# A change to a kernel

A Trainium2 kernel in raw Bass for eight cores. Each change is traced through the code before it is run; then its result is given, and at the end why.

## The inputs

From the reference program:

~~~python
kernel_name = 'mk_seq_postln_d1_jaxref_2048_4cf0e2'
def setup_inputs(seed: int = 0):
    np.random.seed(seed)
    _w = jnp.asarray
    def _L0_attn_setup():
        import jax, jax.numpy as jnp
        import numpy as np
        DIM = 2048
        H = 16
        KV = 4
        D = DIM // H
        G = H // KV
        ROPE_MAX = 2048
        def _rope_cache():
            inv_freq = 1.0 / 10000.0 ** (jnp.arange(0, D, 2, dtype=jnp.float32) / D)
            t = jnp.arange(ROPE_MAX, dtype=jnp.float32)
            freqs = jnp.einsum('i,j->ij', t, inv_freq)
            emb = jnp.concatenate([freqs, freqs], axis=-1)
            return (jnp.cos(emb)[None, None], jnp.sin(emb)[None, None])
        def _rotate_half(x):
            x1, x2 = jnp.split(x, 2, axis=-1)
            return jnp.concatenate([-x2, x1], axis=-1)
        key = jax.random.key(seed)
        ks = jax.random.split(key, 9)
        s = 0.02
        return {'x': jax.random.normal(ks[0], (2, 2048, DIM), dtype=jnp.float32), 'wq': jax.random.normal(ks[1], (DIM, DIM), dtype=jnp.float32) * s, 'bq': jax.random.normal(ks[2], (DIM,), dtype=jnp.float32) * s, 'wk': jax.random.normal(ks[3], (D * KV, DIM), dtype=jnp.float32) * s, 'bk': jax.random.normal(ks[4], (D * KV,), dtype=jnp.float32) * s, 'wv': jax.random.normal(ks[5], (D * KV, DIM), dtype=jnp.float32) * s, 'bv': jax.random.normal(ks[6], (D * KV,), dtype=jnp.float32) * s, 'wo': jax.random.normal(ks[7], (DIM, DIM), dtype=jnp.float32) * s, 'bo': jax.random.normal(ks[8], (DIM,), dtype=jnp.float32) * s}
    _L0_attn_in = _L0_attn_setup()
    def _L0_ffn_setup():
        import jax, jax.numpy as jnp
        import numpy as np
        QMAX = 127.0
        EPS = 1e-08
        def _quant_dequant(v, axis):
            scale = jnp.max(jnp.abs(v), axis=axis, keepdims=True) / QMAX
            scale = jnp.maximum(scale, EPS)
            q = jnp.clip(jnp.round(v / scale), -QMAX, QMAX)
            return q * scale
        def _ste(v, axis):
            return v + jax.lax.stop_gradient(_quant_dequant(v, axis) - v)
        key = jax.random.key(seed)
        k1, k2, k3 = jax.random.split(key, 3)
        H, I = (2048, 5632)
        x = jax.random.normal(k1, (4, 2048, H), dtype=jnp.float32)
        w_gate_up = jax.random.normal(k2, (2 * I, H), dtype=jnp.float32) * H ** (-0.5)
        w_down = jax.random.normal(k3, (H, I), dtype=jnp.float32) * I ** (-0.5)
        return {'x': x, 'w_gate_up': w_gate_up, 'w_down': w_down}
    _L0_ffn_in = _L0_ffn_setup()
    _d = {
        "L0_attn_x": _L0_attn_in["x"],
        "L0_attn_wq": _L0_attn_in["wq"],
        "L0_attn_bq": _L0_attn_in["bq"],
        "L0_attn_wk": _L0_attn_in["wk"],
        "L0_attn_bk": _L0_attn_in["bk"],
        "L0_attn_wv": _L0_attn_in["wv"],
        "L0_attn_bv": _L0_attn_in["bv"],
        "L0_attn_wo": _L0_attn_in["wo"],
        "L0_attn_bo": _L0_attn_in["bo"],
        "L0_ffn_w_gate_up": _L0_ffn_in["w_gate_up"],
        "L0_ffn_w_down": _L0_ffn_in["w_down"],
    }
    _x0 = _d["L0_attn_x"]
    _d["L0_attn_x"] = jax.random.normal(jax.random.fold_in(jax.random.key(seed), 1), (4, 4096, 2048), dtype=_x0.dtype)
    del _x0
    return _d
~~~

## The kernel

This version passes the check below. Parts that the changes do not touch are left out, as marked.

~~~python
import contextlib
import numpy as np
import ml_dtypes
import concourse.bass as bass
import concourse.mybir as mybir
from concourse.bass_utils import run_bass_kernel_spmd
F32 = mybir.dt.float32
BF16 = mybir.dt.bfloat16
F16 = mybir.dt.float16
I32 = mybir.dt.int32
AF = mybir.ActivationFunctionType
ALU = mybir.AluOpType
AX = mybir.AxisListType
BF = ml_dtypes.bfloat16
class Cfg:
    def __init__(self):
        self.S, self.C, self.I, self.H, self.KV, self.TG = (4096, 2048, 5632,
                                                            16, 4, 1024)
        self.T = self.S // 2
        self.D = 128
        self.NC = self.C // 128
        self.NS = self.S // 128
# ... lines 23 to 28 left out
def host_consts(cfg):
    D, H, G, TG = cfg.D, cfg.H, cfg.G, cfg.TG
    half = D // 2
    inv_freq = 1.0 / 10000.0 ** (np.arange(0, D, 2, dtype=np.float64) / D)
    rts = np.zeros((D, H, D), dtype=np.float64)
    for h in range(H):
# ... lines 35 to 37 left out
        R = np.diag(cos)
# ... lines 39 to 49 left out
def host_beta(cfg, core_half):
    NG, NS, T = cfg.NG, cfg.NS, cfg.T
    beta = np.zeros((128, NG * NS), dtype=np.float32)
    for g in range(NG):
        for j in range(NS):
            if j >= NS // 2:
                beta[:, g * NS + j] = float(core_half)
            elif j < g * cfg.NMIX:
                beta[:, g * NS + j] = 1.0
    return beta
class Sem:
    __slots__ = ("h", "n", "name", "log_seen")
    def __init__(self, es, nc, name):
        self.h = es.enter_context(nc.semaphore(name))
        self.n = 0
        self.name = name
        self.log_seen = 0
    def will(self, k=1):
        self.n += k
        assert self.n < 2 ** 31
        return self.n
class Prog:
    ENGS = ("sync", "tensor", "vector", "scalar", "gpsimd")
    def __init__(self):
        self.ops = {e: [] for e in self.ENGS}
    def op(self, eng, meth, *args, waits=(), inc=None, **kw):
        tot = None
        if inc is not None:
            tot = inc[0].will(inc[1])
        self.ops[eng].append((meth, args, kw, tuple(waits), inc))
        return tot
    def wait(self, eng, sem, val):
        if val > 0:
            self.ops[eng].append(("__wait__", (sem, val), {}, (), None))
    def sem_inc(self, eng, sem, k=1):
        tot = sem.will(k)
        self.ops[eng].append(("__inc__", (sem, k), {}, (), None))
        return tot
# ... lines 88 to 113 left out
    def _fx(fix, s, v):
        if fix is None:
            return v
        m = fix.get(s.name)
        return v if m is None else m["map"].get(v, v)
def _build(cfg, collect=None, fix=None):
    nc = bass.Bass("TRN2", target_bir_lowering=False)
    S, T, C, I, H, KV, HD, TG = (cfg.S, cfg.T, cfg.C, cfg.I, cfg.H, cfg.KV,
# ... lines 122 to 124 left out
    KVD = KV * HD
# ... lines 126 to 150 left out
    P = Prog()
    es = contextlib.ExitStack()
    with es:
        _s = lambda nm: Sem(es, nc, nm)
        pe, ve, ac, gp, bar = (_s("pe"), _s("ve"), _s("ac"), _s("gp"),
                               _s("bar"))
        def V(meth, *a, w=(), **k):
            return (ve, P.op("vector", meth, *a, waits=w, inc=(ve, 1), **k))
        def A(out, in_, func, w=(), **k):
            k.setdefault("bias", 0.0)
            k.setdefault("scale", 1.0)
            return (ac, P.op("scalar", "activation", out, in_, func, waits=w,
                             inc=(ac, 1), **k))
        def M(meth, *a, w=(), last=False, **k):
            n = P.op("tensor", meth, *a, waits=w,
                     inc=(pe, 1) if last else None, **k)
            return (pe, n) if last else None
        def GO(meth, *a, w=(), **k):
            return (gp, P.op("gpsimd", meth, *a, waits=w, inc=(gp, 1), **k))
        def D(sem, out, in_, w=()):
            return (sem, P.op("sync", "dma_start", out=out, in_=in_, waits=w,
                              inc=(sem, 16)))
        def GD(sem, out, in_, w=()):
            return (sem, P.op("gpsimd", "dma_start", out=out, in_=in_,
                              waits=w, inc=(sem, 16)))
        def barrier():
            for eng in Prog.ENGS:
                P.sem_inc(eng, bar, 1)
            t = bar.n
            for eng in Prog.ENGS:
                P.wait(eng, bar, t)
        def bcast3(ap, n):
            return bass.AP(ap.tensor, ap.offset,
                           [[ap.ap[0][0], 128], [0, n], [1, ap.ap[-1][1]]])
        BASE = 16512
        R2 = 65536
        CO = 131072
        R3 = CO + 4960
        def at(name, off, cols, dtp):
            return nc.alloc_sbuf_tensor_at(name, [128, cols], dtp,
                                           offset=BASE + off)
        co = [CO]
        def const(name, cols, dtp, size):
            t = at(name, co[0], cols, dtp)
            co[0] += (cols * size + 31) // 32 * 32
            assert co[0] <= R3
            return t
# ... lines 198 to 221 left out
        pS = [nc.alloc_psum_tensor(f"pS{i}", [128, 1024], F32)
              for i in range(2)]
        pV = nc.alloc_psum_tensor("pV", [128, 1024], F32)
        pM = nc.alloc_psum_tensor("pM", [128, 1024], F32)
        half = lambda t, i: t[:, i * 512:(i + 1) * 512]
# ... lines 227 to 265 left out
        hst = [at(f"hst{i}", R3 + 68608 + i * 2048, 512, F32)
               for i in range(4)]
# ... lines 268 to 293 left out
        def stage(src, cast_eng, dst, w=()):
            nonlocal sc_n
            i = sc_n % 3
            sc_n += 1
            ld = D(lst[i], stg[i][:], src,
                   w=[st_free[i]] if i in st_free else ())
            if cast_eng == "v":
                t = V("tensor_copy", dst, stg[i][:], w=[ld] + list(w))
            else:
                t = A(dst, stg[i][:], AF.Identity, w=[ld] + list(w))
            st_free[i] = t
            return t
        hblk = [4, 5, 6, 7, 0, 1, 2, 3]
        x_t, wk_t, wv_t, kv_done = {}, {}, {}, {}
        def load_x(o, cc):
            x_t[o, cc] = stage(
                xb_d[hblk[o], cc], "v",
                xo[:, (o % 4) * 8192 + cc * 2048:
                   (o % 4) * 8192 + (cc + 1) * 2048],
                w=[kv_done[o - 4]] if o >= 4 else ())
# ... lines 314 to 331 left out
        n_id = D(ldr, idf16[:], idh_d)
        wq_ld, wq_free = {}, {}
        def load_wq(n):
            if n < NG * H:
                wq_ld[n] = GD(lwq[n % 2], wqb[n % 2][:], wq_d[n % H],
                              w=[wq_free[n - 2]] if n >= 2 else
                              [kv_done[7] if n else kv_done[1]])
        banks = [half(pS[0], 0), half(pS[0], 1), half(pS[1], 0),
                 half(pS[1], 1), half(pV, 0), half(pV, 1)]
        bfree = [[] for _ in range(6)]
        bn = 0
        m_free = {0: [], 1: []}
# ... lines 344 to 346 left out
        def xs(o, c, a, b):
            s = (o % 4) * 8192 + c * 512
            return xo[:, s + a:s + b]
# ... lines 350 to 362 left out
        def v_mm(o, tt, b, cs):
            tok = None
            for c in cs:
                w = []
                if c % 4 == 0:
                    w = [x_t[o, c // 4], wv_t[c // 4]]
                if c == 0:
                    w += bfree[b]
                tok = M("matmul", banks[b], xs(o, c, tt * 128, tt * 128 + 128),
                        wvb[:, c * KVD:(c + 1) * KVD], start=(c == 0),
                        stop=(c == NC - 1), w=w, last=(c == NC - 1))
            return tok
        def k_ev(o, kv, b, tok):
            ks = k_fm[:, kv * S + hblk[o] * 512:kv * S + (hblk[o] + 1) * 512]
            t = A(ks, banks[b], AF.Identity, bias=bk[:, kv:kv + 1],
                  w=[tok, n_c])
            bfree[b] = [t]
            kq[o, kv] = t
        def k_sq(o, kv):
            i = kv % 2
            ks = k_fm[:, kv * S + hblk[o] * 512:kv * S + (hblk[o] + 1) * 512]
            kq[o, kv] = GO("tensor_tensor", sq[:, i * 512:(i + 1) * 512], ks,
                           ks, ALU.mult, w=[kq[o, kv]] + sq_free[i])
        def k_max(o, kv):
            nonlocal kmx_t
            i = kv % 2
            tok = M("matmul", half(pM, i), onesb[:],
                    sq[:, i * 512:(i + 1) * 512], start=True, stop=True,
                    w=[kq[o, kv], t_ob] + m_free[i], last=True)
            sq_free[i] = [tok]
            kmx_t = V("reduce_max", kmx[:, kv * 8 + o:kv * 8 + o + 1],
                      half(pM, i), axis=AX.X, w=[tok])
            m_free[i] = [kmx_t]
        def v_ev(o, tt, b, tok):
            t = V("tensor_tensor",
                  v_tm[:, (hblk[o] * 4 + tt) * KVD:
                       (hblk[o] * 4 + tt + 1) * KVD],
                  banks[b], bvb[:], ALU.add, w=[tok, n_c])
            bfree[b] = [t]
            return t
# ... lines 403 to 421 left out
        def q_pre(n, th):
            h = n % H
            qs[th] = V("tensor_scalar", qpre[:, th * 512:(th + 1) * 512],
                       half(pM, th), bq[:, h:h + 1], csc[:], ALU.add,
                       ALU.mult, w=[q_h[n, th], n_c, t_sc])
            m_free[th] = [qs[th]]
        def q_rot(n, th):
            h = n % H
            sl = slice(th * 512, (th + 1) * 512)
            tok = M("matmul", half(pM, th), rts[:, h * 128:(h + 1) * 128],
                    qpre[:, sl], start=True, stop=True,
                    w=[qs[th], n_id] + m_free[th], last=True)
            qh_t[n] = V("tensor_copy", qh[n % 2][:, sl], half(pM, th),
                        w=[tok])
            m_free[th] = [qh_t[n]]
            qs[th] = V("tensor_tensor", sq[:, sl], qh[n % 2][:, sl],
                       qh[n % 2][:, sl], ALU.mult, w=[qh_t[n]] + sq_free[th])
        def q_max(n, th):
            tok = M("matmul", half(pM, th), onesb[:],
                    sq[:, th * 512:(th + 1) * 512], start=True, stop=True,
                    w=[qs[th]] + m_free[th], last=True)
            sq_free[th] = [tok]
            qs[th] = V("reduce_max", q2c[:, th:th + 1], half(pM, th),
                       axis=AX.X, w=[tok] + q2_free)
            m_free[th] = [qs[th]]
# ... lines 447 to 546 left out
        NH = NG * H
        NK = NH * NS
# ... lines 549 to 555 left out
        pv_cp, at_st, norm_t = {}, {}, {}
        sat = [_s("sat0"), _s("sat1")]
        def slot(k):
            return pring[:, (k % 12) * TG:(k % 12 + 1) * TG]
# ... lines 560 to 626 left out
        def tree_push(k):
            carry[:] = [tree_l0(k), 0]
            tree_settle()
        def tree_settle():
            lv = carry[1]
            if lv == len(levels):
                levels.append(None)
            if levels[lv] is None:
                levels[lv] = carry[0]
                carry[0] = None
        def tree_merge():
            if carry[0] is None:
                return
            (i, t), lv = carry
            a, ta = levels[lv]
            t = V("tensor_tensor", tree_s[a][:], tree_s[a][:],
                  tree_s[i][:], ALU.add, w=[ta, t])
            pool.append((i, [t]))
            levels[lv] = None
            carry[:] = [(a, t), lv + 1]
            tree_settle()
        def tree_root(n):
            i, t = levels.pop()
            assert all(x is None for x in levels) and carry[0] is None
            levels.clear()
            t = V("tensor_tensor", tree_s[i][:, 0:TG], tree_s[i][:, 0:TG],
                  tree_s[i][:, TG:2 * TG], ALU.add, w=[t])
            root[n] = (i, t)
# ... lines 655 to 659 left out
        def sums(n):
            i, t = root[n]
            ps = pM[0:8, 512:640]
            tok = None
            for c in range(8):
                tok = M("matmul", ps, esel[:, c * 8:(c + 1) * 8],
                        tree_s[i][:, c * 128:(c + 1) * 128], start=(c == 0),
                        stop=(c == 7), w=[t, t_e] + m_free[1] if c == 0 else
                        (), last=(c == 7))
            pool.append((i, [tok]))
            r8 = rr[0:8, (n % 2) * 128:(n % 2 + 1) * 128]
            t = V("reciprocal", r8, ps,
                  w=[tok] + ([rr_st[n - 2]] if n >= 2 else []))
            m_free[1] = [t]
            rr_st[n] = D(srr[n % 2], rrow_d[n % 2], r8,
                         w=[t] + ([rb_ld[n - 2]] if n >= 2 else []))
            row = rrow_d[n % 2]
            rb_ld[n] = D(lrb, rcp[:], bass.AP(row.tensor, row.offset,
                                              [[0, 128], [1, TG]]),
                         w=[rr_st[n]] + ([norm_t[n - 1]] if n else []))
        def norm(n):
            norm_t[n] = V("tensor_tensor", ato[n % 2][:], pvraw[:], rcp[:],
                          ALU.mult, w=[rb_ld[n], pv_cp[n]] +
                          ([at_st[n - 2]] if n >= 2 else []))
            at_st[n] = D(sat[n % 2], at_d[n // H, n % H], ato[n % 2][:],
                         w=[norm_t[n]])
        def pv_copy(n):
            pv_cp[n] = V("tensor_copy", pvraw[:], pV[:],
                         w=[pv_tok[n * NS + NS - 1]] +
                         ([norm_t[n - 1]] if n else []))
        swo = _s("swo")
        wo_pre = []
        def wo_cast(i):
            wo_pre.append(GD(swo, wobf_d[i * 256:(i + 1) * 256, :],
                             wo_d[i * 256:(i + 1) * 256, :]))
# ... lines 695 to 697 left out
        def load_at(tt, w):
            g = tt // 8
            src = at_d[g].rearrange("h p t -> p h t")[
                :, :, (tt % 8) * 128:(tt % 8 + 1) * 128]
            at_ld[tt] = D(lat[tt % 2],
                          ati[tt % 2][:].rearrange("p (h t) -> p h t", t=128),
                          src, w=list(w) + [at_st[g * H + H - 2],
                                            at_st[g * H + H - 1]])
        def q_step(n, j):
            if j >= 23:
                if n + 2 < NH:
                    q_proj(n + 2, j - 23, j - 22)
            elif n + 1 < NH:
                if n == 0 and j < 7:
                    q_proj(1, NC * j // 7, NC * (j + 1) // 7)
                else:
                    q_proj(n + 1, j + 9, j + 10)
        last_l0 = []
        LAG = 3
        scores(0)
        scores(1)
        for k in range(NK):
            n, j = divmod(k, NS)
            exps(k)
            if j == LAG - 1 and n:
                values(k - LAG)
            if k + 2 < NK:
                scores(k + 2)
            if n:
# ... lines 727 to 732 left out
                if j == 22:
                    norm(n - 1)
            if n + 1 < NH:
                if j == 7:
                    q_pre(n + 1, 0)
# ... lines 738 to 749 left out
            q_step(n, j)
            if n == 0 and j == 0:
                load_wq(2)
            if j == 24:
                load_wq(n + 3)
            if 2 <= n < 10 and j == 28:
                wo_cast(n - 2)
            if n == NH - 2 and j == 22:
                wo_ld = D(lwo, wo[:].rearrange("p (c o) -> p c o", o=C),
                          wobf_d.rearrange("(c p) o -> p c o", p=128),
                          w=[q_mm[NH - 1], wo_pre[-1]])
                load_at(0, [q_mm[NH - 2]])
                load_at(1, [q_mm[NH - 1]])
            if k >= LAG and j != LAG - 1:
                values(k - LAG)
            if j % 4 == 3:
# ... lines 766 to 768 left out
        for i in range(LAG):
            values(NK - LAG + i)
        pv_copy(NH - 1)
        for i in range(3):
            tree_merge()
        tree_root(NH - 1)
        pv_end = pv_tok[NK - 1]
        tree_end = last_l0[0]
# ... lines 777 to 780 left out
        n_bo = D(lbo, bob[:], bass.AP(bo_d.tensor, bo_d.offset,
                                      [[0, 128], [1, C]]),
                 w=[pv_end, tree_end])
        xb_t, xt_free, x2_st, x2c_t, qx_t = {}, {}, {}, {}, {}
        q16_rd = {}
        def load_xt(tt):
            if tt < NT:
                ld = D(lxt[tt % 2], xt[tt % 2][:],
                       xown_d[tt * 128:(tt + 1) * 128, :],
                       w=xt_free[tt - 2] if tt >= 2 else [pv_end, tree_end])
                xb_t[tt] = GO("tensor_tensor", xt[tt % 2][:], xt[tt % 2][:],
                              bob[:], ALU.add, w=[ld, n_bo])
        trb = {"n": 0, "ev": [None, None]}
        def transposes(srcs, first):
            b = trb["n"] % 2
            trb["n"] += 1
            ps = half(pM, b).bitcast(F16)
            w = list(first) + ([trb["ev"][b]] if trb["ev"][b] else m_free[b])
            tok = None
            for j, s in enumerate(srcs):
                tok = M("transpose", ps[:, j * 128:(j + 1) * 128], s,
                        idf16[:], w=w if j == 0 else (),
                        last=(j == len(srcs) - 1))
            return b, ps, tok
        wld, quant_t, sc_t, rc_t = {}, {}, {}, {}
        wtr_t, wt_ev, mm_done = {}, {}, {}
        rbuf = lambda r: 0 if r == 1 else r % 4
        qbuf = lambda r: 0 if r == 1 else r % 2
        raw_user = {}
        q_user = {}
        def load_w(r, w=()):
            if r >= 2 * NI:
                return
            b = rbuf(r)
            wl = list(w) + ([quant_t[raw_user[b]]] if b in raw_user else [])
            wld[r] = D(lwr4[b], wraw[b][:], w1_d[r], w=wl)
            raw_user[b] = r
        wmx_t, wmt_t, wsp_t, wsr_t, wr_t, wml_t = {}, {}, {}, {}, {}, {}
        def absmax(r, w=()):
            if r >= 2 * NI:
                return
            wmx_t[r] = V("reduce_max", wmx(r)[:],
                         wraw[rbuf(r)][:].rearrange("p (i k) -> p i k",
                                                    i=128),
                         axis=AX.X, apply_absolute_value=True,
                         w=[wld[r]] + list(w) +
                         ([wmt_t[r - 2]] if r >= 2 else
                          [wmt_t[0]] if r else []))
        def w_scale(r):
            if r >= 2 * NI:
                return
            b = trb["n"] % 2
            trb["n"] += 1
            ps = half(pM, b)[:, 0:128]
            wmt_t[r] = M("transpose", ps, wmx(r)[:], idf32[:],
                         w=[wmx_t[r], n_id] +
                         ([trb["ev"][b]] if trb["ev"][b] else m_free[b]),
                         last=True)
            q = qsc[:, r % 4:r % 4 + 1]
            t = V("reduce_max", q, ps, axis=AX.X, w=[wmt_t[r]])
            trb["ev"][b] = t
            t = V("tensor_scalar", s1a[:, r:r + 1], q, 1.0 / 127.0, 1e-8,
                  ALU.mult, ALU.max, w=[t])
            sc_t[r] = t
            i = r % 4
            col = qsc[:, 4 + i:5 + i]
            rc_t[r] = V("reciprocal", col, s1a[:, r:r + 1],
                        w=[t] + ([wsp_t[r - 4]] if r >= 4 else []))
        def w_spread(r):
            if r >= 2 * NI:
                return
            i = r % 4
            wsp_t[r] = A(wsp(r)[:], onesf32[:], AF.Identity,
                         scale=qsc[:, 4 + i:5 + i],
                         w=[rc_t[r], t_o] +
                         ([wsr_t[r - 2]] if r >= 2 else
                          [wsr_t[0]] if r else []))
        def w_row(r):
            if r >= 2 * NI:
                return
            b = trb["n"] % 2
            trb["n"] += 1
            ps = half(pM, b)[:, 0:128]
            wsr_t[r] = M("transpose", ps, wsp(r)[:], idf32[:],
                         w=[wsp_t[r], n_id] +
                         ([trb["ev"][b]] if trb["ev"][b] else m_free[b]),
                         last=True)
            wr_t[r] = A(wrow(r)[:], ps, AF.Identity,
                        w=[wsr_t[r]] + ([wml_t[r - 2]] if r >= 2 else
                                        [wml_t[0]] if r else []))
            trb["ev"][b] = wr_t[r]
        def quant(r, w=()):
            if r >= 2 * NI:
                return
            b = qbuf(r)
            x = wraw[rbuf(r)][:].rearrange("p (i k) -> p i k", i=128)
            rw = wrow(r)[:]
            wml_t[r] = V("tensor_tensor", x, x,
                         bass.AP(rw.tensor, rw.offset,
                                 [[rw.ap[0][0], 128], [1, 128], [0, NC]]),
                         ALU.mult, w=[wr_t[r], wmx_t[r]])
            wl = list(w) + ([wtr_t[q_user[b]]] if b in q_user else [])
            quant_t[r] = A(wq16[b][:].rearrange("p (k i) -> p k i", i=128),
                           wraw[rbuf(r)][:].rearrange("p (i k) -> p k i",
                                                      i=128),
                           AF.Identity, bias=c1536[:], w=[wml_t[r], t_c] + wl)
            q_user[b] = r
            if r >= 2:
                load_w(r + 4)
        def w_out(r, w=()):
            if r >= 2 * NI:
                return
            p = r // 2
            t = V("tensor_scalar", wT[p % 2][r % 2][:], wq16[qbuf(r)][:],
                  1536.0, None, ALU.subtract,
                  w=[quant_t[r]] + list(w) +
                  ([mm_done[p - 2]] if p >= 2 else []))
            wtr_t[r] = t
            wt_ev[p, r % 2] = t
        xev = {}
        def x_transposes(tt):
            for hf in range(2):
                b, ps, tok = transposes(
                    [q16[tt % 2][:, (hf * 8 + j) * 128:(hf * 8 + j + 1) * 128]
                     for j in range(8)], [qx_t[tt], n_id])
                q16_rd[tt] = tok
                o = xqT[:, hf * 8 * T + tt * 128:]
                dst = bass.AP(o.tensor, o.offset,
                              [[o.ap[0][0], 128], [T, 8], [1, 128]])
                t = V("tensor_scalar", dst,
                      ps.rearrange("p (k c) -> p k c", k=8), 1536.0, None,
                      ALU.subtract, w=[tok])
                trb["ev"][b] = t
                xev[tt] = t
        t_row, sx_t, xc_t = {}, {}, {}
        tr_prev = []
        def x_cols(k, tmp, w):
            for j in range(4):
                c = k * 4 + j
                xc_t[k] = V("tensor_scalar", tmp[:, j * 128:(j + 1) * 128],
                            onesf32[:], sx_all[:, c:c + 1], None, ALU.mult,
                            w=[t_o, sx_t[k * 4 + 3]] + list(w) + tr_prev
                            if j == 0 else ())
        def x_row(k, tmp, ps, wp=()):
            nonlocal tr_prev
            tr = None
            for j in range(4):
                tr = M("transpose", ps[:, j * 128:(j + 1) * 128],
                       tmp[:, j * 128:(j + 1) * 128], idf32[:],
                       w=[xc_t[k], n_id, pv_cp[NH - 1]] + tr_prev + list(wp)
                       if j == 0 else (), last=(j == 3))
            t_row[k] = V("tensor_copy", rowb[:, k * 512:(k + 1) * 512],
                         ps[:, 0:512], w=[tr])
            tr_prev = [tr, t_row[k]]
        lw2 = _s("lw2")
        sp_w2 = _s("sp_w2")
        sp_h4 = [_s(f"sp_h{i}") for i in range(4)]
        w2ld, w2quant_t = {}, {}
        def load_w2(b):
            if b < NC:
                w2ld[b] = D(lw2, w2raw[:], w2_d[b * 128:(b + 1) * 128, :],
                            w=[w2quant_t[b - 1]] if b else [wo_mm])
        y_ev = {}
        rows_tmp = at("rows_tmp", R3 + 18432, 512, F32)
        load_xt(0)
        load_xt(1)
        for tt in range(NT):
            for ob in range(NOB):
                bank = banks[ob]
                tok = None
                w = [at_ld[tt], wo_ld]
                w += [y_ev[tt - 1, ob]] if tt else [e_tok[NK - 1],
                                                   e_tok[NK - 2]]
                for h in range(H):
                    tok = M("matmul", bank, ati[tt % 2][:, h * 128:(h + 1) * 128],
                            wo[:, h * C + ob * 512:h * C + (ob + 1) * 512],
                            start=(h == 0), stop=(h == H - 1),
                            w=w if h == 0 else (), last=(h == H - 1))
                y = xt[tt % 2]
                y_ev[tt, ob] = V("tensor_tensor",
                                 y[:, ob * 512:(ob + 1) * 512], bank,
                                 y[:, ob * 512:(ob + 1) * 512], ALU.add,
                                 w=[tok, xb_t[tt]])
                t = V("bn_stats", bst[:, ob * 6:(ob + 1) * 6],
                      y[:, ob * 512:(ob + 1) * 512], w=[y_ev[tt, ob]])
                if ob == 0 and tt in (10, 13):
                    w_scale(0 if tt == 10 else 1)
                    w_spread(0 if tt == 10 else 1)
                if ob == 0 and tt % 4 == 1 and tt > 1:
                    x_cols(tt // 4 - 1, rows_tmp, [norm_t[NH - 1]])
                if ob == 2:
                    if tt % 4 == 1 and tt > 1:
                        x_row(tt // 4 - 1, rows_tmp, half(pV, 0))
                    if tt == 10:
                        w_row(0)
                    if tt == 11:
                        w_out(0)
                    if tt == 13:
                        w_row(1)
                    if tt == 15:
                        w_out(1, tr_prev)
            wo_mm = tok
            if tt:
                x_transposes(tt - 1)
            if tt + 2 < NT:
                load_at(tt + 2, [wo_mm])
            if tt == NT - 1:
                load_w(2, [wo_mm])
                load_w(3, [wo_mm])
                load_w(4)
                load_w(5, [wo_mm])
# ... lines 992 to 1000 left out
            t = V("reduce_max", lnw[:, 0:1], y[:], axis=AX.X,
                  apply_absolute_value=True, w=[tn])
            sx_t[tt] = V("tensor_scalar", sx_all[:, tt:tt + 1], lnw[:, 0:1],
                         1.0 / 127.0, 1e-8, ALU.mult, ALU.max, w=[t])
# ... lines 1005 to 1009 left out
                         w=[t, tn, t_c] +
                         ([q16_rd[tt - 2]] if tt >= 2 else []))
            x2c_t[tt] = A(x2b[:], y[:], AF.Identity,
                          w=[tn] + ([x2_st[tt - 1]] if tt else []))
            xt_free[tt] = [x2c_t[tt], qx_t[tt]]
            x2_st[tt] = D(sx2, x2_d[tt * 128:(tt + 1) * 128, :], x2b[:],
                          w=[x2c_t[tt]])
            load_xt(tt + 2)
            if tt == 0:
                sums(NH - 1)
            if tt == 1:
                norm(NH - 1)
            if tt == 8:
                load_w(0, [norm_t[NH - 1]])
            if tt == 9:
                absmax(0)
            if tt == 10:
                quant(0)
                load_w(1)
            if tt == 12:
                absmax(1)
            if tt == 13:
                quant(1)
        xr = [xt_free[NT - 2][0], xt_free[NT - 1][0]]
        t_hz = GO("memset", hmax[:], 0.0, w=xr)
        w2rc, w2tr, w2store = {}, {}, {}
        def w2_absmax(b, part):
            q = qsc[:, 8 + part:9 + part]
            HI = I // 2
            t = V("reduce_max", q, w2raw[:, part * HI:(part + 1) * HI],
                  axis=AX.X, apply_absolute_value=True, w=[w2ld[b]])
            if part:
                t = V("tensor_tensor", qsc[:, 10:11], qsc[:, 8:9],
                      qsc[:, 9:10], ALU.max, w=[t])
                t = V("tensor_scalar", s2a[:, b:b + 1], qsc[:, 10:11],
                      1.0 / 127.0, 1e-8, ALU.mult, ALU.max, w=[t])
                w2rc[b] = V("reciprocal", qsc[:, 11:12], s2a[:, b:b + 1],
                            w=[t] + ([w2quant_t[b - 1]] if b else []))
        def w2_quant(b):
            w2quant_t[b] = A(w2q16[:], w2raw[:], AF.Identity, bias=c1536[:],
                             scale=qsc[:, 11:12],
                             w=[w2rc[b], w2ld[b]] +
                             ([w2tr[b - 1]] if b else []))
            load_w2(b + 1)
        def w2_batch(b, j):
            n = min(8, NI - j * 8)
            bk, ps, tok = transposes(
                [w2q16[:, (j * 8 + i) * 128:(j * 8 + i + 1) * 128]
                 for i in range(n)], [w2quant_t[b]])
# ... lines 1059 to 1062 left out
            t = V("tensor_scalar", w2Ts[:, j * 1024:j * 1024 + n * 128],
                  ps[:, 0:n * 128], 1536.0, None, ALU.subtract, w=w)
            trb["ev"][bk] = t
            if j == (NI - 1) // 8:
                w2store[b] = D(sp_w2, w2T_d[b], w2Ts[:], w=[t])
        NST = 4 * NI
# ... lines 1069 to 1078 left out
        ab_t = {}
        pGU = [pS[0], pS[1], pV]
        def finish_h(s):
            p, k = steps[s]
            stt_t[s] = V("scalar_tensor_tensor", hst[s % 4][:],
                         pGU[s % 3][:, 512:1024],
                         s1a[:, 2 * p + 1:2 * p + 2], sg[s % 2][:], ALU.mult,
                         ALU.mult,
                         w=[silu_t[s], sc_t[2 * p + 1]] +
                         ([hs_t[s - 4], hmo[s - 4]] if s >= 4 else
                          tr_prev + [q16_rd[NT - 1], x2_st[NT - 1]]))
            hs_t[s] = D(sp_h4[s % 4],
                        h_d[k * 4:k * 4 + 4, :, p * 128:(p + 1) * 128]
                        .rearrange("q p t -> p q t"),
                        hst[s % 4][:].rearrange("p (q t) -> p q t", t=128),
                        w=[stt_t[s]])
            ab_t[s] = A(hab[s % 2][:], hst[s % 4][:], AF.Abs,
                        w=[stt_t[s]] + ([hmo[s - 2]] if s >= 2 else []))
        def h_max(s):
            k = steps[s][1]
            hm_t[k] = V("tensor_tensor", hmax[:, k * 512:(k + 1) * 512],
                        hab[s % 2][:], hmax[:, k * 512:(k + 1) * 512],
                        ALU.max, w=[ab_t[s], hm_t.get(k, t_hz)])
            hmo[s] = hm_t[k]
        HI2 = NI // 2
        HW = HI2 * 128
        MAGIC = 12582912.0
# ... lines 1106 to 1123 left out
        s2row = at("s2row", R3 + 68608, C, F32)
        pY = [banks[b] for b in (4, 5, 0, 1, 2, 3)]
        pX = [half(pM, 0), half(pM, 1)]
        seq = [(tg, ob, hf) for tg in range(NT // 4) for ob in range(NOB)
               for hf in range(2)]
        sl_ld, sl_free = {}, {}
        def load_slab(n, w=()):
            if n >= len(seq):
                return
            _, ob, hf = seq[n]
            w = list(w) + ([sl_free[n - 3]] if n >= 3 else [])
            for b in range(4):
                sl_ld[n] = D(lsl[n % 3],
                             slab[n % 3][:, b * HW:(b + 1) * HW],
                             w2T_d[ob * 4 + b][:, hf * HW:(hf + 1) * HW],
                             w=w if b == 0 else ())
# ... lines 1140 to 1142 left out
        def load_h(n, w=()):
            if n >= 2 * NT:
                return
            tt, hf = hseq[n]
            hr_ld[n] = D(lhr[n % 2], hraw[n % 2][:],
                         h_d[tt][:, hf * HW:(hf + 1) * HW],
                         w=list(w) + ([hr_free[n - 2]] if n >= 2 else []))
# ... lines 1150 to 1154 left out
        def h_scale(g4):
            px = pX[0]
            tk = None
            for j in range(4):
                tt = g4 * 4 + j
                tk = M("transpose", px[:, j * 128:(j + 1) * 128],
                       hmax[:, tt * 128:(tt + 1) * 128], idf32[:],
                       w=[hm_t[g4]] + px_free[0] if j == 0 else (),
                       last=(j == 3))
            c0, c1 = g4 * 4, g4 * 4 + 4
            t = V("tensor_reduce", qsc[:, 0:4],
# ... lines 1166 to 1175 left out
        def row_cols(cols, w):
            t1 = None
            for j in range(4):
                t1 = A(rtmp[:, j * 128:(j + 1) * 128], onesf32[:],
                       AF.Identity, scale=cols[j],
                       w=[t_o] + list(w) + tmp_rd if j == 0 else ())
            return t1
        def row_out(t1, dst, w=()):
            tr = None
            for j in range(4):
                tr = M("transpose", pX[1][:, j * 128:(j + 1) * 128],
                       rtmp[:, j * 128:(j + 1) * 128], idf32[:],
                       w=[t1, n_id] + px_free[1] if j == 0 else (),
                       last=(j == 3))
            tmp_rd[:] = [tr]
            t = A(dst, pX[1], AF.Identity, w=[tr] + list(w))
            px_free[1] = [t]
            return t
        def h_cols(g4):
            return row_cols([rra[:, g4 * 4 + j:g4 * 4 + j + 1]
                             for j in range(4)], [t_sh[g4], quant_t[87]])
        def h_row(g4, t1):
            t_rr[g4] = row_out(t1, rowb[:, g4 * 512:(g4 + 1) * 512],
                               [gt_t[NST - 7 + 2 * g4]])
        def s2_cols(g4):
            return row_cols([s2a[:, g4 * 4 + j:g4 * 4 + j + 1]
                             for j in range(4)], ())
        def s2_row(g4, t1):
            t_s2[g4] = row_out(t1, s2row[:, g4 * 512:(g4 + 1) * 512], h_all)
# ... lines 1205 to 1232 left out
            if e >= 4:
                quant_h(e - 4, [w2tr[NC - 1], w2store[NC - 1]])
        steps = [divmod(i, 4) for i in range(NST)]
        L = NI - 1
        steps[-8:] = [(q, g) for g in range(4) for q in (L - 1, L)]
        for s in range(NST):
            p, k = steps[s]
            e = s - (NST - 8)
            if s == 0:
                absmax(2, [wo_mm])
                absmax(3)
            elif s == 1:
                w_scale(2)
                w_spread(2)
                w_scale(3)
                w_spread(3)
                absmax(4)
            elif s == 2:
                w_row(2)
                w_row(3)
                quant(2)
                quant(3, xr)
                w_scale(4)
                w_spread(4)
            elif s == 3:
                w_row(4)
                w_out(2, xr)
                w_out(3, xr)
                absmax(5)
            elif e < 0:
                if k == 0:
                    w_scale(2 * (p + 1) + 1)
                    w_spread(2 * (p + 1) + 1)
                    quant(2 * (p + 1))
                    if p == L - 2:
                        absmax(2 * L)
                if k == 1:
                    w_row(2 * (p + 1) + 1)
                    if p == L - 2:
                        w_scale(2 * L)
                        w_spread(2 * L)
                        absmax(2 * L + 1)
                    else:
                        absmax(2 * (p + 2))
                    w_out(2 * (p + 1))
                if k == 2:
                    if p == L - 2:
                        w_row(2 * L)
                        w_scale(2 * L + 1)
                        w_spread(2 * L + 1)
                    else:
                        w_scale(2 * (p + 2))
                        w_spread(2 * (p + 2))
                    quant(2 * (p + 1) + 1)
                    if p == L - 2:
                        quant(2 * L)
                if k == 3:
                    w_out(2 * (p + 1) + 1)
                    if p == L - 2:
                        w_row(2 * L + 1)
                        quant(2 * L + 1)
                    else:
                        w_row(2 * (p + 2))
                        absmax(2 * (p + 2) + 1)
            elif e == 0:
                w_out(2 * L)
                w_out(2 * L + 1)
            for f in w2plan.get(s, ()):
                f()
            if s >= 2 and e <= 1:
                h_max(s - 2)
            if s >= 2:
                finish_h(s - 1)
            if e >= 1:
                h_max(s - 1)
            wm = [wt_ev[p, 0], wt_ev[p, 1], t_row.get(k, t_hz)]
            if s >= 3:
                wm.append(stt_t[s - 3])
            else:
                wm += [y_ev[NT - 1, 3], t_row[2]]
            if p == 0:
                wm.append(xev[k * 4 + 3])
            tok = None
            for gu in range(2):
                for c in range(NC):
                    tok = M("matmul", pGU[s % 3][:, gu * 512:(gu + 1) * 512],
                            wT[p % 2][gu][:, c * 128:(c + 1) * 128],
                            xqT[:, c * T + k * 512:c * T + (k + 1) * 512],
                            start=(c == 0), stop=(c == NC - 1),
                            w=wm if gu == 0 and c == 0 else (),
                            last=(c == NC - 1))
            if k == 3:
                mm_done[p] = tok
            if s == 1:
                x_transposes(NT - 1)
                finish_h(0)
                x_cols(3, hst[3], [x2_st[NT - 1]])
            if s == 2:
                b = trb["n"] % 2
                trb["n"] += 1
                x_row(3, hst[3], half(pM, b), [trb["ev"][b]])
                trb["ev"][b] = t_row[3]
            gt_t[s] = V("tensor_tensor", gt[s % 2][:], pGU[s % 3][:, 0:512],
                        rowb[:, k * 512:(k + 1) * 512], ALU.mult,
                        w=[tok] + ([silu_t[s - 2]] if s >= 2 else []))
            silu_t[s] = A(sg[s % 2][:], gt[s % 2][:], AF.Silu,
                          scale=s1a[:, 2 * p:2 * p + 1],
                          w=[gt_t[s], sc_t[2 * p]] +
                          ([stt_t[s - 2]] if s >= 2 else []))
            if e == 7:
                ffn1_mm = tok
                load_slab(1, [ffn1_mm])
            if e >= 0:
                ffn2_early(e)
# ... lines 1347 to 1354 left out
        def load_x2(n):
            if n < len(xseq):
                tt, ob = xseq[n]
                x2_ld[n] = D(lx2[n % 6], x2c[n % 6][:],
                             x2_d[tt * 128:(tt + 1) * 128,
                                  ob * 512:(ob + 1) * 512],
                             w=[x2_free[n - 6]] if n >= 6 else [ffn1_mm])
# ... lines 1362 to 1368 left out
        qn = 8
        def evict(tt, ob, bank, tok):
            nonlocal xn
            y = yt[tt % 4][:, ob * 512:(ob + 1) * 512]
            w = [tok, t_s2[ob]]
            if ob == 0:
                w += [y_free[tt - 4]] if tt >= 4 else h_all + px_free[0]
            t = V("scalar_tensor_tensor", y, bank, sha[:, tt:tt + 1],
                  s2row[:, ob * 512:(ob + 1) * 512], ALU.mult, ALU.mult, w=w)
            ev = t
            t = V("tensor_tensor", y, y, x2c[xn % 6][:], ALU.add,
                  w=[t, x2_ld[xn]])
# ... lines 1381 to 1384 left out
            bn_t[tt] = V("bn_stats", bst[:, c:c + 6], y, w=[t])
            return ev
        def layer_norm(tt):
            y = yt[tt % 4]
# ... lines 1389 to 1411 left out
        for n, (tg, ob, hf) in enumerate(seq):
            for t4 in range(4):
                tt = tg * 4 + t4
                bank = pY[(ev_n + t4) % 6]
                w = [sl_ld[n]] if t4 == 0 else []
                if ob == 0:
# ... lines 1418 to 1424 left out
                for i in range(HI2):
                    o = slab[n % 3][:, i * 128:]
                    mv = bass.AP(o.tensor, o.offset,
                                 [[o.ap[0][0], 128], [HW, 4], [1, 128]])
                    tok = M("matmul", bank,
                            hq[tt % 5][hf][:, i * 128:(i + 1) * 128], mv,
                            start=(hf == 0 and i == 0),
                            stop=(hf == 1 and i == HI2 - 1),
                            w=w if i == 0 else (), last=(i == HI2 - 1))
                if t4 == 3:
                    sl_free[n] = tok
# ... lines 1436 to 1440 left out
                if hf == 1:
                    ev_t[ev_n + t4] = evict(tt, ob, bank, tok)
                if ob == NOB - 1 and tg + 1 < NT // 4:
                    quant_h(qn)
                    qn += 1
                if ob == NOB - 1 and hf == 1:
                    layer_norm(tt)
                if n == 0 and t4 == 3:
                    row_tok.append(s2_cols(0))
                if n == 1 and t4 < 3:
                    row_tok.append(s2_cols(t4 + 1))
                if n == 2 and t4 < 3:
                    h_scale(t4 + 1)
                if n == 3:
# ... lines 1455 to 1464 left out
        def _(e):
            P.replay("sync", e, nc, collect, fix)
        @blk.tensor
        def _(e):
            P.replay("tensor", e, nc, collect, fix)
        @blk.vector
        def _(e):
            P.replay("vector", e, nc, collect, fix)
        @blk.scalar
        def _(e):
            P.replay("scalar", e, nc, collect, fix)
        @blk.gpsimd
        def _(e):
            P.replay("gpsimd", e, nc, collect, fix)
    return nc
def build(cfg):
    m = {}
    _build(cfg, collect=m)
    return _build(cfg, fix=m)
# ... lines 1484 to 1488 left out
    def chunks(w):
        o = w.shape[0]
        return cc(w.T.reshape(4, 4, 128, o).transpose(0, 2, 1, 3)
                  .reshape(4, 128, 4 * o))
# ... lines 1493 to 1513 left out
def kernel(L0_attn_x, L0_attn_wq, L0_attn_bq, L0_attn_wk, L0_attn_bk,
# ... lines 1515 to 1523 left out
    B = x.shape[0]
    outs = np.empty((B, cfg.S, cfg.C), dtype=np.float32)
    for c in range(8):
        b, half = divmod(c, 2)
# ... lines 1528 to 1530 left out
~~~

## The check

Each version is built for the chip and then run in the instruction-level simulator with its race detector on. The run must end, and the outputs must be finite and agree with the reference within bounds. A version can fail by a data race, a semaphore race, a deadlock, NaN or inf, wrong values, a read of memory that it has not written, or a refusal by the build. The simulator fills memory that was never written with NaN and refuses most reads of bytes that still belong to an earlier tile. The race detector takes semaphore waits and drains, with what follows from them, as order. Queue order serves between TensorE's matmuls and transposes, except in the row-tile case below; on another engine it does not order a compute instruction's write after an earlier compute instruction's read, whatever the distance. It also counts as data races, when nothing orders them, two engines on one PSUM bank and 32-partition quadrant, reads included; two matmuls from different row tiles of one tiling mode into one bank and quadrant; and two Pool instructions in which different Q7 cores both read or both write the same 16 partitions, the cores being counted from each operand's start partition. A wait on an engine's compute instruction covers its earlier compute instructions. Most reads of SBUF or PSUM bytes last written under another tensor's name are refused, padding included.

## Change 1, to the kernel above

~~~diff
--- before.py
+++ after.py
@@ -790,9 +790,9 @@
                        w=xt_free[tt - 2] if tt >= 2 else [pv_end, tree_end])
                 xb_t[tt] = GO("tensor_tensor", xt[tt % 2][:], xt[tt % 2][:],
                               bob[:], ALU.add, w=[ld, n_bo])
-        trb = {"n": 0, "ev": [None, None]}
+        trb = {"n": 0, "ev": [None, None], "banks": 2}
         def transposes(srcs, first):
-            b = trb["n"] % 2
+            b = trb["n"] % trb["banks"]
             trb["n"] += 1
             ps = half(pM, b).bitcast(F16)
             w = list(first) + ([trb["ev"][b]] if trb["ev"][b] else m_free[b])
@@ -816,6 +816,7 @@
             wld[r] = D(lwr4[b], wraw[b][:], w1_d[r], w=wl)
             raw_user[b] = r
         wmx_t, wmt_t, wsp_t, wsr_t, wr_t, wml_t = {}, {}, {}, {}, {}, {}
+        wslot = {"free": [pv_cp[NH - 1]], "bank": half(pV, 1)}
         def absmax(r, w=()):
             if r >= 2 * NI:
                 return
@@ -829,16 +830,12 @@
         def w_scale(r):
             if r >= 2 * NI:
                 return
-            b = trb["n"] % 2
-            trb["n"] += 1
-            ps = half(pM, b)[:, 0:128]
+            ps, w = wslot["bank"][:, 0:128], wslot["free"]
             wmt_t[r] = M("transpose", ps, wmx(r)[:], idf32[:],
-                         w=[wmx_t[r], n_id] +
-                         ([trb["ev"][b]] if trb["ev"][b] else m_free[b]),
-                         last=True)
+                         w=[wmx_t[r], n_id] + w, last=True)
             q = qsc[:, r % 4:r % 4 + 1]
             t = V("reduce_max", q, ps, axis=AX.X, w=[wmt_t[r]])
-            trb["ev"][b] = t
+            wslot["free"] = [t]
             t = V("tensor_scalar", s1a[:, r:r + 1], q, 1.0 / 127.0, 1e-8,
                   ALU.mult, ALU.max, w=[t])
             sc_t[r] = t
@@ -858,17 +855,13 @@
         def w_row(r):
             if r >= 2 * NI:
                 return
-            b = trb["n"] % 2
-            trb["n"] += 1
-            ps = half(pM, b)[:, 0:128]
+            ps, w = wslot["bank"][:, 0:128], wslot["free"]
             wsr_t[r] = M("transpose", ps, wsp(r)[:], idf32[:],
-                         w=[wsp_t[r], n_id] +
-                         ([trb["ev"][b]] if trb["ev"][b] else m_free[b]),
-                         last=True)
+                         w=[wsp_t[r], n_id] + w, last=True)
             wr_t[r] = A(wrow(r)[:], ps, AF.Identity,
                         w=[wsr_t[r]] + ([wml_t[r - 2]] if r >= 2 else
                                         [wml_t[0]] if r else []))
-            trb["ev"][b] = wr_t[r]
+            wslot["free"] = [wr_t[r]]
         def quant(r, w=()):
             if r >= 2 * NI:
                 return
@@ -963,20 +956,20 @@
                                  w=[tok, xb_t[tt]])
                 t = V("bn_stats", bst[:, ob * 6:(ob + 1) * 6],
                       y[:, ob * 512:(ob + 1) * 512], w=[y_ev[tt, ob]])
-                if ob == 0 and tt in (10, 13):
-                    w_scale(0 if tt == 10 else 1)
-                    w_spread(0 if tt == 10 else 1)
+                if ob == 0 and tt % 4 == 2 and tt > 2:
+                    x_row(tt // 4 - 1, rows_tmp, half(pV, 0))
+                if ob == 0 and tt == 14:
+                    w_row(1)
                 if ob == 0 and tt % 4 == 1 and tt > 1:
                     x_cols(tt // 4 - 1, rows_tmp, [norm_t[NH - 1]])
                 if ob == 2:
-                    if tt % 4 == 1 and tt > 1:
-                        x_row(tt // 4 - 1, rows_tmp, half(pV, 0))
+                    if tt in (8, 12):
+                        w_scale(0 if tt == 8 else 1)
+                        w_spread(0 if tt == 8 else 1)
+                    if tt == 9:
+                        w_row(0)
                     if tt == 10:
-                        w_row(0)
-                    if tt == 11:
                         w_out(0)
-                    if tt == 13:
-                        w_row(1)
                     if tt == 15:
                         w_out(1, tr_prev)
             wo_mm = tok
@@ -1019,19 +1012,21 @@
                 sums(NH - 1)
             if tt == 1:
                 norm(NH - 1)
-            if tt == 8:
+            if tt == 6:
                 load_w(0, [norm_t[NH - 1]])
+            if tt == 7:
+                absmax(0)
             if tt == 9:
-                absmax(0)
-            if tt == 10:
                 quant(0)
                 load_w(1)
-            if tt == 12:
+            if tt == 11:
                 absmax(1)
-            if tt == 13:
+            if tt == 14:
                 quant(1)
         xr = [xt_free[NT - 2][0], xt_free[NT - 1][0]]
         t_hz = GO("memset", hmax[:], 0.0, w=xr)
+        trb["banks"] = 1
+        wslot.update(free=[trb["ev"][1]], bank=half(pM, 1))
         w2rc, w2tr, w2store = {}, {}, {}
         def w2_absmax(b, part):
             q = qsc[:, 8 + part:9 + part]
@@ -1242,18 +1237,10 @@
                 absmax(2, [wo_mm])
                 absmax(3)
             elif s == 1:
-                w_scale(2)
-                w_spread(2)
-                w_scale(3)
-                w_spread(3)
-                absmax(4)
+                pass
             elif s == 2:
                 w_row(2)
-                w_row(3)
                 quant(2)
-                quant(3, xr)
-                w_scale(4)
-                w_spread(4)
             elif s == 3:
                 w_row(4)
                 w_out(2, xr)
@@ -1305,7 +1292,7 @@
                 finish_h(s - 1)
             if e >= 1:
                 h_max(s - 1)
-            wm = [wt_ev[p, 0], wt_ev[p, 1], t_row.get(k, t_hz)]
+            wm = [wt_ev[p, 0], t_row.get(k, t_hz)]
             if s >= 3:
                 wm.append(stt_t[s - 3])
             else:
@@ -1314,12 +1301,23 @@
                 wm.append(xev[k * 4 + 3])
             tok = None
             for gu in range(2):
+                if gu and s == 1:
+                    for r in (2, 3):
+                        w_scale(r)
+                        w_spread(r)
+                    absmax(4)
+                if gu and s == 2:
+                    w_row(3)
+                    quant(3, xr)
+                    w_scale(4)
+                    w_spread(4)
                 for c in range(NC):
                     tok = M("matmul", pGU[s % 3][:, gu * 512:(gu + 1) * 512],
                             wT[p % 2][gu][:, c * 128:(c + 1) * 128],
                             xqT[:, c * T + k * 512:c * T + (k + 1) * 512],
                             start=(c == 0), stop=(c == NC - 1),
-                            w=wm if gu == 0 and c == 0 else (),
+                            w=() if c else wm if gu == 0 else
+                            [wt_ev[p, 1]],
                             last=(c == NC - 1))
             if k == 3:
                 mm_done[p] = tok
@@ -1328,10 +1326,8 @@
                 finish_h(0)
                 x_cols(3, hst[3], [x2_st[NT - 1]])
             if s == 2:
-                b = trb["n"] % 2
-                trb["n"] += 1
-                x_row(3, hst[3], half(pM, b), [trb["ev"][b]])
-                trb["ev"][b] = t_row[3]
+                x_row(3, hst[3], half(pM, 0), [trb["ev"][0]])
+                trb["ev"][0] = t_row[3]
             gt_t[s] = V("tensor_tensor", gt[s % 2][:], pGU[s % 3][:, 0:512],
                         rowb[:, k * 512:(k + 1) * 512], ALU.mult,
                         w=[tok] + ([silu_t[s - 2]] if s >= 2 else []))
~~~

### Trace

1. Hunks in order.
 - `trb` gains `"banks": 2`, and `transposes` takes `n % banks` over the pM halves (PSUM banks 6 and 7).
 - New `wslot`: free token `pv_cp[NH-1]`, bank `half(pV, 1)`.
 - `w_scale` and `w_row` use `wslot` (128 fp32 columns) instead of `trb`.
 - wo loop: `x_row` moves to tt 6, 10, 14 at ob 0. `w_scale`/`w_spread` move to tt 8 and 12 at ob 2. `w_row(0)` goes to tt 9, `w_row(1)` to tt 14 ob 0, `w_out(0)` to tt 10.
 - Tile ends: `load_w(0)` at 6, `absmax(0)` at 7, `quant(0)`/`load_w(1)` at 9, `absmax(1)` at 11, `quant(1)` at 14.
 - After that loop: `banks` = 1, `wslot` = `half(pM, 1)` with `trb["ev"][1]`.
 - FFN1 steps 1 and 2: scale, row and quant work moves between the gate and up groups; `wt_ev[p, 1]` moves to the up group.
 - `x_row(3)` is fixed on `half(pM, 0)`.

2. PSUM map by allocation order: pS[0] is banks 0-1, pS[1] 2-3, pV 4-5, pM 6-7. With C = 2048 and 512 columns per ob, the wo loop uses `banks[0..3]`, so pV is idle there except for `x_row` in bank 4 and now `wslot` in bank 5.

3. First use of bank 5: `w_scale(0)` at tt 8 waits on `wmx_t[0]`, `n_id` and `pv_cp[NH-1]`. That copy waits for `pv_tok[NH*NS-1]`, so the last attention write and its reader precede it. The dictionary is built after `pv_copy(NH - 1)`, so the token exists.

4. Chain in bank 5. `w_scale(0)` leaves its Vector `reduce_max`; `w_row(0)` waits on it and leaves `wr_t[0]`; `w_scale(1)` at tt 12 waits on `wr_t[0]`; `w_row(1)` at 14 waits on the `reduce_max` of 1. Each PE write follows the single reader of the previous one. Bank 4's Vector copy in `x_row` is a different bank, so the collision rule in the Trainium skill's "PSUM — Partial Sum Buffer" is not met.

5. Is every token for r = 0 and 1 made before use? r = 0: load 6, absmax 7, scale 8, row 9 (ob 2), quant 9 (tile end), out 10. r = 1: load 9 after `quant(0)`, waiting on `quant_t[0]` for wraw[0]; absmax 11 waits on `wmt_t[0]`; scale/spread 12, the spread waiting on `wsr_t[0]`; row 14, with `wr_t[1]` waiting on `wml_t[0]`; quant 14 waits on `wtr_t[0]`; out 15. No lookup misses.

6. Does `load_w(0)` at tt 6 lose cover from the sync queue? The store `at_st[NH-1]` reads `ato`, and `norm_t` alone does not cover that read. In tile 6, `load_at(8, ...)` is emitted earlier on sync; tt 8 has g = 1, so it waits on `at_st[H + H - 1]` = `at_st[NH-1]`. Sync issues the weight load only after that wait, so this closes.

7. `rows_tmp` now lives from tt 5/9/13 ob 0 to tt 6/10/14 ob 0. `x_cols(1)` at 9 waits on `tr_prev` of the tt 6 row; `x_cols(2)` at 13 on that of 10. `w_out(1, tr_prev)` at 15 sees the tt 14 tokens. Could something written between, such as wq16[0] or `wrow(0)` at tt 9, share R3+18432? Their offsets are left out. The only weight write carrying `tr_prev` is `w_out(1)`, which suggests that the sharing buffer is wT[0][1], still written at 15. wraw[0] cannot share it, since the earlier schedule held it loaded across `x_cols(1)`. This stays the one layout uncertainty.

8. pM in the wo loop. `x_transposes` runs for tiles 0 to 14 there: 30 calls, b alternating 0 and 1. The first b = 1 call uses `m_free[1]`, already updated by `sums(NH - 1)` at tile 0. After 30 calls `ev[1]` is the last eviction of bank 7, and `wslot.update` takes exactly it.

9. FFN1 step 0: `absmax(2)` and `absmax(3)` wait on `wmt_t[0]` and `wmt_t[1]`. The gate group waits on `wt_ev[0, 0]`, `t_row[0]`, `y_ev[15, 3]`, `t_row[2]` and `xev[3]`. The up group reads `wT[0][1]` and waits on `wt_ev[0, 1]`. The expression `() if c else wm if gu == 0 else [...]` puts the waits at c = 0 of each group.

10. Step 1: after the gate group, `w_scale(2)` waits on `ev[1]`, and `w_scale(3)` on the `reduce_max` of 2. `absmax(4)` waits on `wmt_t[2]` and `wld[4]`, whose load waits on `quant_t[1]` from tt 14. The intervening transposes go to bank 7 while the up group fills `pGU[1]`, so no open accumulation bank is touched.

11. `x_transposes(15)` makes two calls on bank 6. The second waits on the Vector eviction of the first through `ev[0]`; that eviction is emitted earlier and waits only on the first transpose.

12. Step 2: pGU[2] is pV. Bank 4's last reader is `t_row[2]`, in `wm`. Does the up group overwrite bank 5 while ScalarE still reads it for `wr_t[1]`? `wt_ev[0, 1]` is `w_out(1)`, which waits on `quant_t[1]`, which waits on `wml_t[1]`, which waits on `wr_t[1]`. PE waits on `wt_ev[0, 1]` already in step 0, so the read is over.

13. Still step 2: `w_row(2)` waits on `reduce_max(3)`, `w_row(3)` on `wr_t[2]`, `w_scale(4)` on `wr_t[3]`. ScalarE before `wr_t[3]` holds `quant_t[2]` and `ab_t[1]`, which depend on step 1 results and earlier. `quant(2)` needs `wtr_t[1]`, made at tile 15. `x_row(3)` in bank 6 waits on `ev[0]` and then replaces it. No printed wait names a later emission, so no cycle forms.

14. Step 3: `w_out(3, xr)` finds `quant_t[3]`; `absmax(5)` finds `wmt_t[3]`; step 4's up group finds `wt_ev[1, 1]`. A middle trip such as s = 40 (p = 10, k = 0) runs `w_scale(23)` on bank 7 while w2 transposes use bank 6, each with its own free token. pGU reuse keeps `stt_t[s - 3]`.

15. FFN2 takes pM halves as `pX`. The initial `px_free` is left out; might it rely on the stale `ev[1]`? `h_row`'s transpose in bank 7 waits on `t1`, a ScalarE op after `quant_t[87]`, which follows `wr_t[87]`, the last bank-7 read. For bank 6, `h_scale` waits on Vector's `hm_t`, and the printed evictions of bank 6 are earlier Vector work. `w2_batch` is partly left out, but it takes its bank from `transposes` and stores `ev[bk]`.

16. Operand legality: fp32 transposes into 128 columns of a bank as before, and VectorE and ScalarE reads of PSUM. The shapes are unchanged.

17. Weighing: the printed lines show no missing wait, missing token or cycle. The riskiest new access is the step 2 up-group write into bank 5 after ScalarE's `wr_t[1]`, closed by `[wt_ev[p, 1]]`. What remains is the unseen layout around `rows_tmp` and the hidden users of pM. The forecast is a pass.

Verdict before the run: it passes the check (chance of passing: 84 in 100).

### Result

The version passed the check. It also gave the right result on a Trainium2 chip.

## Why change 1 passed

A near version failed with a data race:

~~~text
PsumBankConflict: PSUM bank conflict (core 0): PE WRITE(pM) and the earlier DVE READ(pM) both use PSUM bank 7, partitions 0-31, and nothing orders them: the earlier instruction is DVE instruction #1637 and engine PE is only synchronized with DVE instructions through #1635.
Prior Instruction I-27580 : DVE TensorReduce out=[dt.float32@qsc_62_set+2:[[16, 128], [1, 1]]] in=[dt.float32@pM_set+512:[[1024, 128], [1, 128]]] op=AluOpType.max axis=AxisListType.X  update:S[ve]++1
[cut]
~~~

From that version to this one:

~~~diff
--- before.py
+++ after.py
@@ -817,9 +817,5 @@
             raw_user[b] = r
         wmx_t, wmt_t, wsp_t, wsr_t, wr_t, wml_t = {}, {}, {}, {}, {}, {}
-        wslot = {"n": 0, "free": [[pv_cp[NH - 1]]] * 4, "bank": half(pV, 1)}
-        def w_slot():
-            i = wslot["n"] % 4
-            wslot["n"] += 1
-            return i, wslot["bank"][:, i * 128:(i + 1) * 128], wslot["free"][i]
+        wslot = {"free": [pv_cp[NH - 1]], "bank": half(pV, 1)}
         def absmax(r, w=()):
             if r >= 2 * NI:
@@ -835,10 +831,10 @@
             if r >= 2 * NI:
                 return
-            i, ps, w = w_slot()
+            ps, w = wslot["bank"][:, 0:128], wslot["free"]
             wmt_t[r] = M("transpose", ps, wmx(r)[:], idf32[:],
                          w=[wmx_t[r], n_id] + w, last=True)
             q = qsc[:, r % 4:r % 4 + 1]
             t = V("reduce_max", q, ps, axis=AX.X, w=[wmt_t[r]])
-            wslot["free"][i] = [t]
+            wslot["free"] = [t]
             t = V("tensor_scalar", s1a[:, r:r + 1], q, 1.0 / 127.0, 1e-8,
                   ALU.mult, ALU.max, w=[t])
@@ -860,5 +856,5 @@
             if r >= 2 * NI:
                 return
-            i, ps, w = w_slot()
+            ps, w = wslot["bank"][:, 0:128], wslot["free"]
             wsr_t[r] = M("transpose", ps, wsp(r)[:], idf32[:],
                          w=[wsp_t[r], n_id] + w, last=True)
@@ -866,5 +862,5 @@
                         w=[wsr_t[r]] + ([wml_t[r - 2]] if r >= 2 else
                                         [wml_t[0]] if r else []))
-            wslot["free"][i] = [wr_t[r]]
+            wslot["free"] = [wr_t[r]]
         def quant(r, w=()):
             if r >= 2 * NI:
@@ -1031,5 +1027,5 @@
         t_hz = GO("memset", hmax[:], 0.0, w=xr)
         trb["banks"] = 1
-        wslot.update(free=[[trb["ev"][1]]] * 4, bank=half(pM, 1))
+        wslot.update(free=[trb["ev"][1]], bank=half(pM, 1))
         w2rc, w2tr, w2store = {}, {}, {}
         def w2_absmax(b, part):
~~~

The easiest place to break is the new shared bank. Pairs of PE transposes and readers on VectorE or ScalarE now follow each other in one PSUM bank. In `w_scale` and `w_row` each transpose takes `wslot["free"]`, and each reader replaces it, by `wslot["free"] = [t]` or `wslot["free"] = [wr_t[r]]`. So PE never writes the bank before its latest weight reader is done.

The near version kept four 128-column slots with one free token each. A transpose into the next slot then waited only on that slot's older user, although all four slots are one bank. The message shows this: DVE #1637 reads `pM_set+512`, slot 0 of bank 7, into `qsc_62_set+2`, while PE is synchronized only through #1635. Column 2 means `r % 4 == 2`. After four earlier slot uses, `w_scale(2)` takes slot 0, so the pair is likely its `reduce_max` and the transpose of `w_scale(3)` in slot 1.

The deciding rule, that two engines on one bank and quadrant must be ordered whatever the columns, comes from the message and the Trainium skill's "PSUM — Partial Sum Buffer".

The move out of bank 5 is closed by `[wt_ev[p, 1]]`: `w_out(1)` follows `quant_t[1]`, `wml_t[1]` and `wr_t[1]`. The near version on a chip: not run.

The trace in hindsight. The forecast was right. Steps 4, 10 and 13 decided it: they follow the single free token from reader to next transpose, which is the order the near version lacked. Step 12 closes the handover of bank 5. One detail of step 13 is false: `quant_t[2]` does not rest on step 1 and earlier alone, since it waits through `wml_t[2]` and `wr_t[2]` on the transpose of step 2's own `w_row(2)`. PE issues that transpose before the gate group and `w_row(3)`, so the conclusion that no cycle forms stands. Step 7 rested on left-out offsets and guessed what `rows_tmp` shares; step 15 rested on the left-out start of `px_free` and the left-out part of `w2_batch`. The pass settles both doubts for the simulator, and the chip's right result agrees. Step 17 named bank 5 as riskiest, while the near version's fault was in bank 7, a place that step 10 had covered.

To carry over. When small PE transposes are moved into a shared PSUM bank, check that each waits for the bank's latest reader on another engine, not merely for the last reader of its own columns.
